# A change to a kernel

A Trainium2 kernel in raw Bass. Each change is traced through the code before it is run; then its result is given, and at the end why.

## The inputs

From the reference program:

~~~python
kernel_name = 'mk_perceiver_d1_seqx_r4_7771d5'
~~~

The reference program's inputs, by name, type and shape:

~~~text
x: float32 [64, 64, 256]
ctx_768: float32 [64, 256, 192]
L0_xattn_Wq: float32 [256, 1024]
L0_xattn_Wk: float32 [192, 1024]
L0_xattn_Wv: float32 [192, 1024]
L0_xattn_Wo: float32 [1024, 256]
L0_xattn_bo: float32 [256]
L0_attn_wq: float32 [1024, 256]
L0_attn_wk: float32 [1024, 256]
L0_attn_wv: float32 [1024, 256]
L0_attn_wo: float32 [256, 1024]
L0_ffn_router_kernel_DE: float32 [256, 8]
L0_ffn_kernel_gating_EDF: float32 [8, 256, 512]
L0_ffn_kernel_up_EDF: float32 [8, 256, 512]
L0_ffn_kernel_down_EFD: float32 [8, 512, 256]
~~~

## The kernel

This version passes the check below. Parts that the changes do not touch are left out, as marked.

~~~python
from contextlib import ExitStack
import concourse.bass as bass
from concourse import mybir
ALU = mybir.AluOpType
ACT = mybir.ActivationFunctionType
AX_X = mybir.AxisListType.X
F32 = mybir.dt.float32
F32R = mybir.dt.float32r
P = 128
HEAD = 64
FILLS = 9
EPS = 1e-5
MASKED = -1e30
DMA = 16
def wait(eng, sem, value):
    if isinstance(value, int) and value <= 0:
        return
    eng.wait_ge(sem, value)
def f32(ap):
    return ap.bitcast(F32)
def split_hi_act(nc, hi, src, scale=None):
    if scale is None:
        return nc.scalar.copy(hi, src)
    return nc.scalar.mul(hi, src, scale)
def round_pool(nc, hi, src, zero):
    return nc.gpsimd.tensor_tensor(hi, src, zero[:].to_broadcast(list(src.shape)), ALU.add)
def split_lo_dve(nc, lo, src, hi, scale=None):
    if scale is None:
        return nc.vector.tensor_tensor(lo, src, f32(hi), ALU.subtract)
    return nc.vector.scalar_tensor_tensor(out=lo, in0=src, scalar=scale, in1=f32(hi),
                                          op0=ALU.mult, op1=ALU.subtract)
# ... lines 32 to 37 left out
def layer_kernel(nc, x, ctx_t, wq, wk, wv, wo, bo, sq, sk, sv, so, router, w_gate, w_up, w_down, out):
    NTOK, D = x.shape
    TILES = NTOK // P
    DC = D // P
    _, C, TJ = ctx_t.shape
    J = TJ // 2
    REM = C - P
    E = wq.shape[1]
    PAIRS = E // P
    GROUPS = TILES // 2
    STEPS = TILES * PAIRS
    EXPERTS, _, F = w_gate.shape
    FC = F // P
    HALF = 512
    SCALE = HEAD ** -0.5
    assert REM == HEAD and DC == 2 and PAIRS == 8 and HALF == 2 * J and E == 2 * HALF
    with ExitStack() as root:
        def sem(name):
            return root.enter_context(nc.semaphore(name))
        def sbuf(stack, name, shape, dt=F32):
            return stack.enter_context(nc.sbuf_tensor(name, shape, dt))
        def psum(stack, name, shape=(P, HALF)):
            return stack.enter_context(nc.psum_tensor(name, list(shape), F32))
        x_sb = sbuf(root, "x_sb", [P, TILES, D])
        ident = sbuf(root, "ident", [P, P])
# ... lines 63 to 96 stand in the diff
            return dict(
                stats=sbuf(stack, f"ln_stats_{phase}", [P, 2, 6]),
                mv=sbuf(stack, f"ln_mv_{phase}", [P, 2, 2]),
                veps=sbuf(stack, f"ln_veps_{phase}", [P, 2]),
                rstd=sbuf(stack, f"ln_rstd_{phase}", [P, 2]),
                xn=sbuf(stack, f"ln_xn_{phase}", [P, 2, D]),
                gate=sbuf(stack, f"ln_gate_{phase}", [P, 1]), s_gate=sem(f"ln_gate_done_{phase}"),
                s_stats=sem(f"ln_stats_done_{phase}"), s_mv=sem(f"ln_mv_done_{phase}"),
                s_veps=sem(f"ln_veps_done_{phase}"), s_rstd=sem(f"ln_rstd_done_{phase}"),
                s_xn=sem(f"ln_xn_done_{phase}"))
        def ln_stats(dve, ln, g):
            wait(dve, ln["s_xn"], 2 * g)
            for u in range(2):
                nc.vector.bn_stats(ln["stats"][:, u, :], x_sb[:, 2 * g + u, :]).then_inc(ln["s_stats"], 1)
# ... lines 111 to 120 left out
        def ln_apply(dve, ln, g):
            dve.wait_ge(ln["s_rstd"], g + 1)
            for u in range(2):
                nc.vector.tensor_scalar(ln["xn"][:, u, :], x_sb[:, 2 * g + u, :], ln["mv"][:, u, 0:1],
                                        ln["rstd"][:, u:u + 1], ALU.subtract, ALU.mult).then_inc(ln["s_xn"], 1)
        SLOT_TILES = 2 * TILES + 2 * EXPERTS + 1
        assert SLOT_TILES % FILLS == 0
# ... lines 128 to 144 stand in the diff
                nc.gpsimd.memset(ident[:], 0.0).then_inc(s_const, 1)
                nc.gpsimd.memset(mask[:], 0.0).then_inc(s_const, 1)
                nc.gpsimd.memset(neg_half[:], -0.5).then_inc(s_const, 1)
                nc.gpsimd.memset(zero[:], 0.0).then_inc(s_const, 1)
                pool.wait_ge(s_const, 5)
                nc.gpsimd.affine_select(out=ident[:], in_=ident[:], compare_op=ALU.not_equal, fill=1.0, base=0,
                                        pattern=[[-1, P]], channel_multiplier=1).then_inc(s_const, 1)
                nc.gpsimd.affine_select(out=mask[:], in_=mask[:], compare_op=ALU.is_ge, fill=MASKED, base=0,
                                        pattern=[[0, 4], [-1, P]], channel_multiplier=1).then_inc(s_const, 1)
                pool.wait_ge(s_const, 7)
                nc.gpsimd.memset(mask[HEAD:P, :, 0:HEAD], MASKED).then_inc(s_const, 1)
                pool.wait_ge(s_const, 8)
        with ExitStack() as ph:
            bo_b = sbuf(ph, "bo_b", [P, D])
            wq_hi, wq_lo = pair_of(ph, "wq", DC * E)
# ... lines 160 to 173 stand in the diff
            cx_rem = sbuf(ph, "cx_rem", [P, 2, HALF], F32R)
            qbd_hi = sbuf(ph, "qbd_hi", [P, PAIRS, 4, P], F32R)
# ... lines 176 to 178 left out
            v_sb = sbuf(ph, "v_sb", [P, 4, E])
            p_sb = sbuf(ph, "p_sb", [P, 4, HALF])
            pt_sb = sbuf(ph, "pt_sb", [P, 2, HALF])
            ot_hi = sbuf(ph, "ot_hi", [P, PAIRS, P], F32R)
            ot_lo = sbuf(ph, "ot_lo", [P, PAIRS, P], F32R)
            xt_hi = sbuf(ph, "xt_hi", [P, DC, 2 * P], F32R)
            xt_lo = sbuf(ph, "xt_lo", [P, DC, 2 * P], F32R)
            nmax = sbuf(ph, "nmax", [P, 4, 2])
# ... lines 187 to 192 stand in the diff
            t_ps = psum(ph, "t_ps")
            o_ps = psum(ph, "o_ps")
            m_ps = psum(ph, "m_ps")
            y_ps = psum(ph, "y_ps")
            s_bo = sem("x_bo_loaded")
# ... lines 198 to 202 left out
            q_mm, q_hi_done, q_done = sem("x_q_mm"), sem("x_q_hi"), sem("x_q_split")
# ... lines 204 to 210 left out
            def run_tiles(eng, tile):
                for u in range(2):
                    tile(u, u, first=(u == 0), last=False, look=True)
                with eng.Fori(1, GROUPS - 1) as g:
                    for u in range(2):
                        tile(2 * g + u, u, first=False, last=False, look=True)
                for u in range(2):
                    tile(TILES - 2 + u, u, first=False, last=(u == 1), look=False)
                tile(TILES, 0, first=False, last=False, look=False, drain=True)
# ... lines 220 to 234 stand in the diff
            @block.gpsimd
            def _(pool):
                nc.gpsimd.memset(f32(qbd_hi[:]), 0.0).then_inc(s_zero, 1)
                nc.gpsimd.memset(f32(qbd_lo[:]), 0.0).then_inc(s_zero, 1)
                def split_part(t, u, part):
                    raw = ctx_raw[:, u]
                    if part == 0:
                        pool.wait_ge(s_raw[u], 3 * DMA * (t // 2 + 1))
# ... lines 243 to 250 left out
                def tile(t, u, first, last, look, drain=False):
                    for p in range(PAIRS):
# ... lines 253 to 262 left out
                        if p == 6 and not first:
                            pool.wait_ge(y_added, t)
                            if isinstance(t, int) and t == 1:
                                pool.wait_ge(s_bo, DMA)
# ... lines 267 to 273 left out
            def _(pe):
                def project_q(m, pair):
                    wait(pe, q_done, m)
                    c = slice(pair * P, (pair + 1) * P)
                    three_pass(pe, m_ps[:, 0:2 * P], [
                        x for d in range(DC) for x in hi_lo(wq_hi[:, d * E:][:, c], wq_lo[:, d * E:][:, c],
                                                            xt_hi[:, d, :], xt_lo[:, d, :])]).then_inc(q_mm, 1)
                def turn_x(g):
                    pe.wait_ge(ln["s_xn"], 2 * g + 2)
                    wait(pe, q_done, PAIRS * g)
                    for d in range(DC):
                        for u in range(2):
                            mm = pe.transpose(m_ps[:, (2 * d + u) * P:(2 * d + u + 1) * P],
                                              ln["xn"][:, u, d * P:(d + 1) * P], ident[:])
                    mm.then_inc(xt_mm, 1)
                def tile(t, u, first, last, look, drain=False):
                    for p in range(PAIRS):
# ... lines 291 to 296 stand in the diff
                            wait(pe, k_lo_done, n)
                            c0, c1 = slice(p * P, (p + 1) * P), slice(E + p * P, E + (p + 1) * P)
                            three_pass(pe, k_ps[:], hi_lo(wk_hi[:, c0], wk_lo[:, c0], cx_hi[:, u, :], cx_lo[:, u, :]) + [
                                (wk_hi[:, c1], cx_rem[:, u, :]), (wk_lo[:, c1], cx_rem[:, u, :])]).then_inc(k_mm, 1)
                        if (not first if p < LAG_S else cur):
                            q, uq = (p - 1) % PAIRS, (u if p else 1 - u)
                            wait(pe, k_lo_done, n)
                            if not drain:
                                wait(pe, q_done, PAIRS * (t // 2) + p if p else 0)
                            wait(pe, exp_done, n - 2)
                            for b in range(2):
                                keys = slice(b * J, (b + 1) * J)
                                mm = three_pass(pe, s_ps[1 - w][:, keys], hi_lo(
# ... lines 310 to 315 stand in the diff
                            project_q(PAIRS * (t // 2 + 1) + p - 1, p - 1)
                        if u == 0 and p == 0 and not first and cur:
                            project_q(PAIRS * (t // 2) + PAIRS - 1, PAIRS - 1)
                        if cur:
                            jt, half = p % 4, p // 4
                            wait(pe, v_done, n)
                            rows = slice(jt * P, (jt + 1) * P)
                            c0 = slice(half * HALF, (half + 1) * HALF)
                            c1 = slice(E + half * HALF, E + (half + 1) * HALF)
                            three_pass(pe, v_ps[:], hi_lo(cx_hi[:, u, rows], cx_lo[:, u, rows], wv_hi[:, c0], wv_lo[:, c0]) + [
                                (cx_rem[:, u, rows], wv_hi[:, c1]), (cx_rem[:, u, rows], wv_lo[:, c1])]).then_inc(v_mm, 1)
# ... lines 327 to 333 left out
                        if (not first if p < LAG_PV else cur):
# ... lines 335 to 339 left out
                            for b in range(2):
                                for j in range(2):
                                    k = 2 * b + j
                                    mm = pe.matmul(o_ps[:, (2 * w + b) * P:(2 * w + b + 1) * P],
                                                   v_sb[:, k, q * P:(q + 1) * P], pt_sb[:, w, k * P:(k + 1) * P],
# ... lines 345 to 362 stand in the diff
                return (ps[r, 0:2 * P].rearrange("p (b q) -> p b q", b=4), qbd[r, pair, :, h * HEAD:(h + 1) * HEAD])
            def diag(h, w):
# ... lines 365 to 370 left out
            def _(act):
                def q_hi(m, pair, used):
                    act.wait_ge(q_mm, m + 1)
                    wait(act, s_mm, used)
                    for h in range(2):
                        src, dst = heads(m_ps, qbd_hi, pair, h)
                        split_hi_act(nc, dst, src, SCALE).then_inc(q_hi_done, 1)
                def xt_hi_copy(g):
                    act.wait_ge(xt_mm, g + 1)
                    wait(act, q_mm, PAIRS * g)
                    split_hi_act(nc, xt_hi[:].rearrange("p d t -> p (d t)"), m_ps[:]).then_inc(xt_hi_done, 1)
                def tile(t, u, first, last, look, drain=False):
                    for p in range(PAIRS):
                        n = PAIRS * t + p
                        cur, w = not drain, p % 2
                        if cur:
                            act.wait_ge(k_mm, n + 1)
                            wait(act, s_mm, n - 1)
                            split_hi_act(nc, kt_hi[:, w, :], k_ps[:]).then_inc(k_hi_done, 1)
# ... lines 390 to 401 stand in the diff
                            q_hi(PAIRS * (t // 2) + PAIRS - 1, PAIRS - 1, n)
# ... lines 403 to 408 stand in the diff
                            if p >= LAG_PV:
# ... lines 410 to 421 stand in the diff
                def q_lo(m, pair):
                    dve.wait_ge(q_hi_done, 2 * m + 2)
                    for h in range(2):
                        src, dst = heads(m_ps, qbd_lo, pair, h)
                        _, hi = heads(m_ps, qbd_hi, pair, h)
                        lo = split_lo_dve(nc, dst, src, hi, SCALE)
                    lo.then_inc(q_done, 1)
                def xt_lo_copy(g):
                    dve.wait_ge(xt_hi_done, g + 1)
                    split_lo_dve(nc, xt_lo[:].rearrange("p d t -> p (d t)"), m_ps[:],
                                 xt_hi[:].rearrange("p d t -> p (d t)")).then_inc(xt_done, 1)
                def tile(t, u, first, last, look, drain=False):
                    for p in range(PAIRS):
                        n = PAIRS * t + p
                        cur, w = not drain, p % 2
                        if cur:
                            dve.wait_ge(k_hi_done, n + 1)
                            split_lo_dve(nc, kt_lo[:, w, :], k_ps[:], kt_hi[:, w, :]).then_inc(k_lo_done, 1)
                        if (not first if p < LAG_S else cur):
# ... lines 441 to 446 stand in the diff
                            q_lo(PAIRS * (t // 2) + PAIRS - 1, PAIRS - 1)
                        if (not first if p < LAG_T else cur):
                            dve.wait_ge(t_mm, n - 2)
                            wait(dve, pv_mm, n - 4)
                            nc.vector.tensor_copy(pt_sb[:, 1 - w, :], t_ps[:]).then_inc(t_done, 1)
# ... lines 452 to 454 left out
                        if w == 1 and (not first if p < LAG_PV else cur):
                            dve.wait_ge(ot_hi_done, PAIRS * t + p - 3)
                            q = (p - 4) % PAIRS
                            for h in range(2):
                                lo = split_lo_dve(nc, ot_part(ot_lo, h, q), diag(h, w), ot_part(ot_hi, h, q))
                            lo.then_inc(ot_done, 1)
                        if p == 5 and not first:
                            dve.wait_ge(y_mm, t)
                            nc.vector.tensor_tensor(x_sb[:, t - 1, :], y_ps[:, 0:D], x_sb[:, t - 1, :],
# ... lines 464 to 471 stand in the diff
                            wait(dve, xt_mm, t // 2 + 1)
                            ln_apply(dve, ln, t // 2 + 1)
# ... lines 474 to 495 stand in the diff
            qt_lo = sbuf(ph, "sqt_lo", [P, 2, 2 * P], F32R)
            kbd_hi = sbuf(ph, "skbd_hi", [P, 2, 2, 2, P], F32R)
            kbd_lo = sbuf(ph, "skbd_lo", [P, 2, 2, 2, P], F32R)
            v_sb = sbuf(ph, "sv_sb", [P, 2, E])
            sm_sb = sbuf(ph, "sm_sb", [P, 2, HALF])
            p_sb = sbuf(ph, "sp_sb", [P, 4, HALF])
            pt_sb = sbuf(ph, "spt_sb", [P, 2, HALF])
            ot_hi = sbuf(ph, "sot_hi", [P, PAIRS, 2 * P], F32R)
            ot_lo = sbuf(ph, "sot_lo", [P, PAIRS, 2 * P], F32R)
            nmax = sbuf(ph, "snmax", [P, 4, 4])
# ... lines 506 to 511 stand in the diff
            t_ps = psum(ph, "st_ps")
# ... lines 513 to 524 left out
            def run_groups(eng, group):
                for g in range(2):
                    group(g, g, first=(g == 0), look=True, look2=True)
                with eng.Fori(1, GROUPS // 2 - 1) as i:
                    for x in range(2):
                        group(2 * i + x, x, first=False, look=True, look2=True)
                for x in range(2):
# ... lines 532 to 537 stand in the diff
                nc.gpsimd.memset(f32(kbd_lo[:]), 0.0).then_inc(s_zero, 1)
                def group(g, x, first, look, look2=False, drain=False):
                    for p in range(PAIRS):
                        n = PAIRS * g + p
                        if p == 7 and look2:
                            ln_rstd(pool, ln, g + 2)
                        if (not first if p < LAG_NORM else not drain):
                            pool.wait_ge(rinv_done, n - 2)
                            prob = p_sb[:, (p - 3) % 4, :].rearrange("p (k j) -> p k j", k=4)
                            inv = rinv[:, (p - 3) % 4, :].unsqueeze(2).to_broadcast([P, 4, P])
                            nc.gpsimd.tensor_tensor(prob, prob, inv, ALU.mult).then_inc(norm_done, 1)
                for g in range(2):
                    ln_rstd(pool, ln, g)
                run_groups(pool, group)
            @block.tensor
            def _(pe):
                def turn_x(g):
                    pe.wait_ge(ln["s_xn"], 2 * g + 2)
                    wait(pe, v_done, 4 * g - 2)
                    for d in range(DC):
                        for u in range(2):
                            mm = pe.transpose(v_ps[:, (2 * d + u) * P:(2 * d + u + 1) * P],
                                              ln["xn"][:, u, d * P:(d + 1) * P], ident[:])
                    mm.then_inc(xt_mm, 1)
                def group(g, x, first, look, look2=False, drain=False):
                    for p in range(PAIRS):
                        n = PAIRS * g + p
# ... lines 565 to 570 stand in the diff
                                mm = three_pass(pe, qk_ps[w][:, i * 2 * P:(i + 1) * 2 * P], [
                                    o for d in range(DC) for o in hi_lo(
                                        hi[:, d * E + p * P:d * E + (p + 1) * P], lo[:, d * E + p * P:d * E + (p + 1) * P],
# ... lines 574 to 593 left out
                        if (not first if p < LAG_PV else cur):
# ... lines 595 to 600 left out
                            for u in range(2):
                                for h in range(2):
                                    k = 2 * u + h
                                    mm = pe.matmul(o_ps[h * HEAD:(h + 1) * HEAD, (2 * w2 + u) * P:(2 * w2 + u + 1) * P],
                                                   v_sb[:, u, q * P + h * HEAD:q * P + (h + 1) * HEAD],
                                                   pt_sb[:, w2, k * P:(k + 1) * P], start=True, stop=True)
                            mm.then_inc(pv_mm, 1)
                        if cur and w == 0:
# ... lines 609 to 614 stand in the diff
                                o for d in range(DC) for o in hi_lo(
                                    xt_hi[:, x, d, rows], xt_lo[:, x, d, rows],
                                    wv_hi[:, d * E + half * HALF:d * E + (half + 1) * HALF],
# ... lines 618 to 623 stand in the diff
                            for u in range(2):
                                tok = slice(u * P, (u + 1) * P)
# ... lines 626 to 638 left out
            def _(act):
                def xt_hi_copy(g, x):
                    act.wait_ge(xt_mm, g + 1)
                    wait(act, v_mm, 4 * (g - 1))
                    split_hi_act(nc, xt_hi[:, x].rearrange("p d t -> p (d t)"), v_ps[:]).then_inc(xt_hi_done, 1)
                def group(g, x, first, look, look2=False, drain=False):
                    for p in range(PAIRS):
                        n = PAIRS * g + p
                        cur, w = not drain, p % 2
                        if cur:
                            act.wait_ge(qk_mm, n + 1)
                            wait(act, s_mm, n - 1)
                            split_hi_act(nc, qt_hi[:, w, :], qk_ps[w][:, 0:2 * P], SCALE).then_inc(qk_hi_done, 1)
                            for h in range(2):
                                src, dst = k_part(kbd_hi, w, h)
                                split_hi_act(nc, dst, src).then_inc(qk_hi_done, 1)
                        if (not first if p < LAG_EXP else cur):
# ... lines 656 to 671 stand in the diff
                            act.wait_ge(pv_mm, n - 4)
                            if p >= LAG_PV:
                                wait(act, y_mm, g)
# ... lines 675 to 680 stand in the diff
            def _(dve):
                def xt_lo_copy(g, x):
                    dve.wait_ge(xt_hi_done, g + 1)
                    split_lo_dve(nc, xt_lo[:, x].rearrange("p d t -> p (d t)"), v_ps[:],
                                 xt_hi[:, x].rearrange("p d t -> p (d t)")).then_inc(xt_done, 1)
                def group(g, x, first, look, look2=False, drain=False):
                    for p in range(PAIRS):
                        n = PAIRS * g + p
                        cur, w = not drain, p % 2
                        if cur:
                            dve.wait_ge(qk_hi_done, 3 * n + 3)
                            split_lo_dve(nc, qt_lo[:, w, :], qk_ps[w][:, 0:2 * P], qt_hi[:, w, :], SCALE)
                            for h in range(2):
                                src, dst = k_part(kbd_lo, w, h)
                                lo = split_lo_dve(nc, dst, src, k_part(kbd_hi, w, h)[1])
                            lo.then_inc(qk_done, 1)
# ... lines 697 to 699 left out
                        if (not first if p < LAG_S else cur):
# ... lines 701 to 705 left out
                            nc.vector.tensor_reduce(nmax[:, (p - 1) % 4, :], sm_sb[:, 1 - w, :].rearrange("p (k j) -> p k j", k=4),
                                                    AX_X, ALU.max, negate=True).then_inc(max_done, 1)
                        if (not first if p < LAG_T else cur):
# ... lines 709 to 714 stand in the diff
                            q = (p - 5) % PAIRS
                            dve.wait_ge(ot_hi_done, PAIRS // 2 * g + (p - 4) // 2)
                            split_lo_dve(nc, ot_lo[:, q - 1:q + 1, :].rearrange("p a t -> p (a t)"), o_ps[:],
# ... lines 718 to 726 left out
                            ln_stats(dve, ln, g + 2)
                ln_stats(dve, ln, 0)
# ... lines 729 to 734 stand in the diff
    _, TILES, D = x_sb.shape
    DC = D // P
    GROUPS = TILES // 2
    EXPERTS, _, F = w_gate.shape
# ... lines 739 to 743 left out
    with ExitStack() as ph:
# ... lines 745 to 748 left out
        with ExitStack() as rt:
# ... lines 750 to 782 left out
            s_router, s_rz, s_rh, s_rl, s_const = sem("f_router"), sem("f_rz"), sem("f_rh"), sem("f_rl"), sem("f_const")
# ... lines 784 to 790 left out
            block = rt.enter_context(nc.Block())
            @block.sync
            def _(sp):
                sp.dma_start(r_raw[:], router.rearrange("(c p) e -> p c e", p=P)).then_inc(s_router, DMA)
                sp.wait_ge(s_router, DMA)
            @block.gpsimd
            def _(pool):
                nc.gpsimd.memset(half_pow[:], -0.5).then_inc(s_const, 1)
                nc.gpsimd.memset(f32(r_hi[:]), 0.0).then_inc(s_rz, 1)
                nc.gpsimd.memset(f32(r_lo[:]), 0.0).then_inc(s_rz, 1)
                pool.wait_ge(s_const, 1)
                pool.wait_ge(s_veps, 1)
                nc.gpsimd.tensor_tensor(rstd[:], veps[:], half_pow[:], ALU.pow).then_inc(s_rstd, 1)
                for e in range(EXPERTS):
                    nc.gpsimd.memset(rank[:, :, e:e + 1], float(EXPERTS - e)).then_inc(s_const, 1)
                nc.gpsimd.memset(ones[:], 1.0).then_inc(s_const, 1)
                pool.wait_ge(s_const, EXPERTS + 2)
                nc.gpsimd.affine_select(out=before[:], in_=ones[:], compare_op=ALU.is_gt, fill=0.0, base=0,
                                        pattern=[[1, P]], channel_multiplier=-1).then_inc(s_const, 1)
                pool.wait_ge(s_slots, 2)
                pool.wait_ge(s_fill, FILLS * DMA)
                for t in range(TILES):
                    for k in range(2):
                        pool.indirect_dma_start(
                            out=slots, out_offset=bass.IndirectOffsetOnAxis(ap=slot[k][:, t:t + 1], axis=0),
                            in_=xn_sb[:, t, :], in_offset=None).then_inc(s_scattered, DMA)
                pool.wait_ge(s_scattered, 2 * TILES * DMA)
            @block.tensor
            def _(pe):
                def turn_x(g):
                    pe.wait_ge(s_xn, 2 * g + 2)
                    wait(pe, xt_l, g - 1)
                    for d in range(DC):
                        for u in range(2):
                            mm = pe.transpose(xt_ps[g % 2][:, (2 * d + u) * P:(2 * d + u + 1) * P],
                                              xn_sb[:, 2 * g + u, d * P:(d + 1) * P], ident[:])
                    mm.then_inc(xt_mm, 1)
# ... lines 828 to 848 left out
                pe.wait_ge(s_const, EXPERTS + 3)
# ... lines 850 to 854 left out
            def _(act):
                act.wait_ge(s_router, DMA)
                act.wait_ge(s_rz, 2)
                nc.scalar.copy(r_hi[:, :, 0:EXPERTS], r_raw[:]).then_inc(s_rh, 1)
                for i in range(GROUPS + 1):
                    if i < GROUPS:
                        act.wait_ge(xt_mm, i + 1)
                        wait(act, lt_mm, i - 1)
                        split_hi_act(nc, xt_hi[:, i % 2].rearrange("p d t -> p (d t)"), xt_ps[i % 2][:]).then_inc(xt_h, 1)
# ... lines 864 to 873 left out
            def _(dve):
# ... lines 875 to 988 left out
            def _(sp):
                total = tile_count(sp)
                sp.dma_start(xs_sb[:], slots[0:P, :]).then_inc(s_xs, DMA)
                with sp.Fori(1, total + 1) as i:
                    sp.wait_ge(xt_mm, i)
                    sp.dma_start(xs_sb[:], slots[rows(i), :]).then_inc(s_xs, DMA)
                sp.wait_ge(s_xs, DMA * total + DMA)
                sp.sem_inc(s_ended, 1)
# ... lines 997 to 1016 left out
                def turn_x(i):
                    pe.wait_ge(s_xs, DMA * i + DMA)
                    wait(pe, xt_l, i)
                    for d in range(DC):
                        mm = pe.transpose(xt_ps[:, d * P:(d + 1) * P], xs_sb[:, d * P:(d + 1) * P], ident[:])
                    mm.then_inc(xt_mm, 1)
# ... lines 1023 to 1096 left out
                def xt_lo_copy(i):
                    dve.wait_ge(xt_h, i + 1)
                    split_lo_dve(nc, xt_lo[:], xt_ps[:, 0:D], xt_hi[:]).then_inc(xt_l, 1)
# ... lines 1100 to 1121 left out
        block = ph.enter_context(nc.Block())
        @block.gpsimd
        def _(pool):
            for t in range(TILES):
                wait(pool, s_sum, t - BUFS + 1)
                for k in range(2):
                    pool.indirect_dma_start(
                        out=y_sb[:, t % BUFS, k, :], out_offset=None, in_=slots,
                        in_offset=bass.IndirectOffsetOnAxis(ap=slot[k][:, t:t + 1], axis=0)).then_inc(s_y[t % BUFS], DMA)
        @block.vector
        def _(dve):
            def add(t, k):
                return nc.vector.scalar_tensor_tensor(
                    out=x_sb[:, t, :], in0=y_sb[:, t % BUFS, k, :], scalar=gate[k][:, t:t + 1], in1=x_sb[:, t, :],
                    op0=ALU.mult, op1=ALU.add)
            for t in range(TILES):
                dve.wait_ge(s_y[t % BUFS], 2 * DMA * (t // BUFS + 1))
                add(t, 0).then_inc(s_half, 1)
                dve.wait_ge(s_half, t + 1)
                add(t, 1).then_inc(s_sum, 1)
        @block.sync
        def _(sp):
            dram = out.rearrange("(t p) d -> p t d", p=P)
            for t in range(0, TILES, STORE):
                sp.wait_ge(s_sum, t + STORE)
                sp.dma_start(dram[:, t:t + STORE, :], x_sb[:, t:t + STORE, :]).then_inc(s_out, DMA)
            sp.wait_ge(s_out, TILES // STORE * DMA)
def kernel(**inputs):
# ... lines 1150 to 1154 left out
    B, S, D = x.shape
    _, J, C = a["ctx_768"].shape
# ... lines 1157 to 1177 left out
~~~

## The check

Each version is built for the chip and then run in the instruction-level simulator with its race detector on. The run must end, and the outputs must be finite and agree with the reference within bounds. A version can fail by a data race, a semaphore race, a deadlock, NaN or inf, wrong values, a read of memory that it has not written, or a refusal by the build. The simulator fills memory that was never written with NaN and refuses most reads of bytes that still belong to an earlier tile.

## Change 1, to the kernel above

~~~diff
--- before.py
+++ after.py
@@ -63,34 +63,29 @@
         mask = sbuf(root, "mask", [P, 4, P])
         neg_half = sbuf(root, "neg_half", [P, 2])
         zero = sbuf(root, "zero", [P, 1])
-        def load_weights(phase, jobs):
-            with ExitStack() as st:
-                stage = sbuf(st, f"stage_{phase}", [P, 2, 2048])
-                loaded = [sem(f"w_loaded_{phase}_{i}") for i in range(2)]
-                his = sem(f"w_hi_{phase}")
-                los = sem(f"w_lo_{phase}")
-                block = st.enter_context(nc.Block())
-                @block.sync
-                def _(sp):
-                    for n, (dmas, cols, hi, lo) in enumerate(jobs):
-                        wait(sp, los, n - 1)
-                        for (r0, r1, c0, c1, src) in dmas:
-                            dst = stage[r0:r1, n % 2, c0:c1]
-                            if len(src.shape) == 3:
-                                dst = dst.rearrange("p (c n) -> p c n", c=src.shape[1])
-                            sp.dma_start(dst, src).then_inc(loaded[n % 2], DMA)
-                def arrived(n):
-                    return DMA * sum(len(jobs[m][0]) for m in range(n % 2, n + 1, 2))
-                @block.scalar
-                def _(act):
-                    for n, (dmas, cols, hi, lo) in enumerate(jobs):
-                        act.wait_ge(loaded[n % 2], arrived(n))
-                        split_hi_act(nc, hi, stage[:, n % 2, 0:cols]).then_inc(his, 1)
-                @block.vector
-                def _(dve):
-                    for n, (dmas, cols, hi, lo) in enumerate(jobs):
-                        dve.wait_ge(his, n + 1)
-                        split_lo_dve(nc, lo, stage[:, n % 2, 0:cols], hi).then_inc(los, 1)
+        class Weights:
+            def __init__(self, phase, jobs):
+                self.jobs = jobs
+                self.loaded = [sem(f"w_loaded_{phase}_{i}") for i in range(len(jobs))]
+                self.his, self.los = sem(f"w_hi_{phase}"), sem(f"w_lo_{phase}")
+            def load(self, sp, n):
+                for dst, src in self.jobs[n][0]:
+                    sp.dma_start(dst, src).then_inc(self.loaded[n], DMA)
+            def split_hi(self, act, n):
+                dmas, stage, hi, lo = self.jobs[n]
+                act.wait_ge(self.loaded[n], DMA * len(dmas))
+                split_hi_act(nc, hi, stage).then_inc(self.his, 1)
+            def split_lo(self, dve, n):
+                dmas, stage, hi, lo = self.jobs[n]
+                dve.wait_ge(self.his, n + 1)
+                split_lo_dve(nc, lo, stage, hi).then_inc(self.los, 1)
+            def wait_split(self, eng, jobs):
+                eng.wait_ge(self.los, jobs)
+        def plain_jobs(w, hi, lo, stages):
+            w = w.rearrange("(c p) n -> p c n", p=P)
+            half = w.shape[1] // 2
+            return [([(st.rearrange("p (c n) -> p c n", c=half), w[:, i * half:(i + 1) * half, :])], st,
+                     hi[:, i * E:(i + 1) * E], lo[:, i * E:(i + 1) * E]) for i, st in enumerate(stages)]
         def pair_of(stack, name, cols):
             return (sbuf(stack, name + "_hi", [P, cols], F32R), sbuf(stack, name + "_lo", [P, cols], F32R))
         def ln_buffers(stack, phase):
@@ -128,17 +123,11 @@
         slots = nc.dram_tensor("slots", (SLOT_TILES * P, D), F32, kind="Internal").ap()
         blank = sbuf(root, "blank", [P, D])
         s_fill = sem("slots_filled")
-        s_x = sem("x_loaded")
+        s_x = [sem("x_first_loaded"), sem("x_rest_loaded")]
+        X_FIRST = 4
+        x_dram = x.rearrange("(t p) d -> p t d", p=P)
         s_const = sem("const_ready")
         with nc.Block() as block:
-            @block.sync
-            def _(sp):
-                sp.dma_start(x_sb[:], x.rearrange("(t p) d -> p t d", p=P)).then_inc(s_x, DMA)
-                sp.wait_ge(s_x, DMA)
-                sp.wait_ge(s_const, 1)
-                for n in range(FILLS):
-                    fill = slots.rearrange("(n t p) d -> n p t d", n=FILLS, p=P)[n]
-                    sp.dma_start(fill, blank[:].unsqueeze(1).to_broadcast([P, SLOT_TILES // FILLS, D])).then_inc(s_fill, DMA)
             @block.gpsimd
             def _(pool):
                 nc.gpsimd.memset(blank[:], 0.0).then_inc(s_const, 1)
@@ -160,14 +149,6 @@
             wk_hi, wk_lo = pair_of(ph, "wk", 2 * E)
             wv_hi, wv_lo = pair_of(ph, "wv", 2 * E)
             wo_hi, wo_lo = pair_of(ph, "wo", PAIRS * D)
-            def rows_192(w):
-                return [(0, P, 0, E, w[0:P, :]), (0, REM, E, 2 * E, w[P:C, :]), (REM, P, E, 2 * E, w[P:C, :])]
-            load_weights("x", [
-                ([(0, P, 0, DC * E, wq.rearrange("(c p) n -> p c n", p=P))], DC * E, wq_hi[:], wq_lo[:]),
-                (rows_192(wk), 2 * E, wk_hi[:], wk_lo[:]),
-                (rows_192(wv), 2 * E, wv_hi[:], wv_lo[:]),
-                ([(0, P, 0, PAIRS * D, wo.rearrange("(c p) n -> p c n", p=P))], PAIRS * D, wo_hi[:], wo_lo[:]),
-            ])
             ctx_raw = sbuf(ph, "ctx_raw", [P, 2, 2, HALF])
             cx_hi = sbuf(ph, "cx_hi", [P, 2, HALF], F32R)
             cx_lo = sbuf(ph, "cx_lo", [P, 2, HALF], F32R)
@@ -187,6 +168,16 @@
             rsum = sbuf(ph, "rsum", [P, 4, 2])
             rinv = sbuf(ph, "rinv", [P, 4, 2])
             ln = ln_buffers(ph, "x")
+            def jobs_192(w, hi, lo, stages):
+                return [([(stages[0], w[0:P, :])], stages[0], hi[:, 0:E], lo[:, 0:E]),
+                        ([(stages[1][0:REM], w[P:C, :]), (stages[1][REM:P], w[P:C, :])], stages[1],
+                         hi[:, E:2 * E], lo[:, E:2 * E])]
+            p_flat = p_sb[:].rearrange("p k j -> p (k j)")
+            weights = Weights("x", plain_jobs(wq, wq_hi, wq_lo, [v_sb[:, i, :] for i in range(2)])
+                              + jobs_192(wk, wk_hi, wk_lo, [v_sb[:, i, :] for i in range(2, 4)])
+                              + jobs_192(wv, wv_hi, wv_lo, [p_flat[:, i * E:(i + 1) * E] for i in range(2)])
+                              + plain_jobs(wo, wo_hi, wo_lo, [b.rearrange("p k j -> p (k j)") for b in (pt_sb[:], ctx_raw[:, 1])]))
+            Q_SPLIT, K_SPLIT, V_SPLIT, O_SPLIT = 2, 4, 6, 8
             k_ps = psum(ph, "k_ps")
             v_ps = psum(ph, "v_ps")
             s_ps = [psum(ph, f"s_ps{i}") for i in range(2)]
@@ -220,15 +211,25 @@
             block = ph.enter_context(nc.Block())
             @block.sync
             def _(sp):
-                sp.dma_start(bo_b[:], bo.partition_broadcast(P)).then_inc(s_bo, DMA)
                 def load(t, u):
                     wait(sp, s_ctx, 3 * (t - 1))
                     wait(sp, s_rem, t - 1)
                     sp.dma_start(ctx_raw[:, u, 0, :], ctx_t[t, 0:P, :]).then_inc(s_raw[u], DMA)
                     sp.dma_start(ctx_raw[0:REM, u, 1, :], ctx_t[t, P:C, :]).then_inc(s_raw[u], DMA)
                     sp.dma_start(ctx_raw[REM:P, u, 1, :], ctx_t[t, P:C, :]).then_inc(s_raw[u], DMA)
-                for t in range(2):
-                    load(t, t)
+                sp.dma_start(x_sb[:, 0:X_FIRST, :], x_dram[:, 0:X_FIRST, :]).then_inc(s_x[0], DMA)
+                for n in range(Q_SPLIT):
+                    weights.load(sp, n)
+                load(0, 0)
+                for n in range(Q_SPLIT, O_SPLIT):
+                    weights.load(sp, n)
+                weights.wait_split(sp, O_SPLIT)
+                load(1, 1)
+                sp.dma_start(x_sb[:, X_FIRST:, :], x_dram[:, X_FIRST:, :]).then_inc(s_x[1], DMA)
+                sp.dma_start(bo_b[:], bo.partition_broadcast(P)).then_inc(s_bo, DMA)
+                for n in range(FILLS):
+                    fill = slots.rearrange("(n t p) d -> n p t d", n=FILLS, p=P)[n]
+                    sp.dma_start(fill, blank[:].unsqueeze(1).to_broadcast([P, SLOT_TILES // FILLS, D])).then_inc(s_fill, DMA)
                 with sp.Fori(1, GROUPS) as g:
                     for u in range(2):
                         load(2 * g + u, u)
@@ -291,6 +292,8 @@
                         n = PAIRS * t + p
                         cur, w = not drain, p % 2
                         if cur:
+                            if p == 0 and first:
+                                weights.wait_split(pe, K_SPLIT)
                             if p == 0:
                                 pe.wait_ge(s_ctx, 3 * t + 3)
                                 pe.wait_ge(s_rem, t + 1)
@@ -310,6 +313,12 @@
                                     qbd_hi[:, q, 2 * uq + b, :], qbd_lo[:, q, 2 * uq + b, :],
                                     kt_hi[:, 1 - w, keys], kt_lo[:, 1 - w, keys]))
                             mm.then_inc(s_mm, 1)
+                        if first:
+                            project_q(p, p)
+                            if p == 0:
+                                weights.wait_split(pe, V_SPLIT)
+                        if p == 0 and u == 1 and isinstance(t, int) and look:
+                            turn_x(1)
                         if u == 1 and p and look:
                             if p == 1:
                                 pe.wait_ge(xt_done, t // 2 + 2)
@@ -345,18 +354,19 @@
                                                    start=(j == 0), stop=(j == 1))
                             mm.then_inc(pv_mm, 1)
                         if p == 4 and not first:
+                            if isinstance(t, int) and t == 1:
+                                weights.wait_split(pe, O_SPLIT)
                             pe.wait_ge(ot_done, PAIRS // 2 * t)
                             wait(pe, y_added, t - 1)
                             three_pass(pe, y_ps[:, 0:D], [
                                 x for q in range(PAIRS) for x in hi_lo(
                                     ot_hi[:, q, :], ot_lo[:, q, :], wo_hi[:, q * D:(q + 1) * D],
                                     wo_lo[:, q * D:(q + 1) * D])]).then_inc(y_mm, 1)
-                        if p == 4 and u == 0 and look:
+                        if p == 4 and u == 0 and look and not first:
                             turn_x(t // 2 + 1)
                 turn_x(0)
+                weights.wait_split(pe, Q_SPLIT)
                 pe.wait_ge(xt_done, 1)
-                for pair in range(PAIRS):
-                    project_q(pair, pair)
                 run_tiles(pe, tile)
             def heads(ps, qbd, pair, h):
                 r = slice(h * HEAD, (h + 1) * HEAD)
@@ -390,12 +400,24 @@
                         if (not first if p < LAG_S else cur):
                             act.wait_ge(max_done, n)
                             wait(act, t_mm, n - 4)
+                            if first and p == 1:
+                                weights.wait_split(act, V_SPLIT)
                             k = (p - 1) % 4
                             for b in range(2):
                                 ex = nc.scalar.activation(p_sb[:, k, b * J:(b + 1) * J], s_ps[1 - w][:, b * J:(b + 1) * J],
                                                           ACT.Exp, bias=nmax[:, k, b:b + 1], scale=1.0,
                                                           accum_out=rsum[:, k, b:b + 1])
                             ex.then_inc(exp_done, 1)
+                        if first:
+                            q_hi(p, p, 0)
+                            if p == 0:
+                                weights.split_hi(act, K_SPLIT)
+                                weights.split_hi(act, K_SPLIT + 1)
+                            if p == 2:
+                                weights.split_hi(act, V_SPLIT)
+                                weights.split_hi(act, V_SPLIT + 1)
+                        if p == 0 and u == 1 and isinstance(t, int) and look:
+                            xt_hi_copy(1)
                         if u == 1 and p and look:
                             q_hi(PAIRS * (t // 2 + 1) + p - 1, p - 1, n)
                         if u == 0 and p == 0 and not first and cur:
@@ -403,6 +425,8 @@
                         if cur:
                             act.wait_ge(v_mm, n + 1)
                             wait(act, pv_mm, PAIRS * t - (4 if p < 4 else 0))
+                            if first and p == 0:
+                                weights.wait_split(act, K_SPLIT)
                             nc.scalar.copy(v_sb[:, p % 4, p // 4 * HALF:(p // 4 + 1) * HALF], v_ps[:]).then_inc(v_done, 1)
                         if w == 1 and (not first if p < LAG_PV else cur):
                             act.wait_ge(pv_mm, n - 3)
@@ -410,12 +434,12 @@
                                 wait(act, y_mm, t)
                             for h in range(2):
                                 split_hi_act(nc, ot_part(ot_hi, h, (p - 4) % PAIRS), diag(h, w)).then_inc(ot_hi_done, 1)
-                        if p == 4 and u == 0 and look:
+                        if p == 4 and u == 0 and look and not first:
                             xt_hi_copy(t // 2 + 1)
                 xt_hi_copy(0)
+                for n in range(K_SPLIT):
+                    weights.split_hi(act, n)
                 act.wait_ge(s_zero, 2)
-                for pair in range(PAIRS):
-                    q_hi(pair, pair, 0)
                 run_tiles(act, tile)
             @block.vector
             def _(dve):
@@ -441,6 +465,16 @@
                             dve.wait_ge(s_mm, n)
                             nc.vector.tensor_reduce(nmax[:, (p - 1) % 4, :], s_ps[1 - w][:].rearrange("p (b j) -> p b j", b=2),
                                                     AX_X, ALU.max, negate=True).then_inc(max_done, 1)
+                        if first:
+                            q_lo(p, p)
+                            if p == 0:
+                                weights.split_lo(dve, K_SPLIT)
+                                weights.split_lo(dve, K_SPLIT + 1)
+                            if p == 2:
+                                weights.split_lo(dve, V_SPLIT)
+                                weights.split_lo(dve, V_SPLIT + 1)
+                        if p == 0 and u == 1 and isinstance(t, int) and look:
+                            xt_lo_copy(1)
                         if u == 1 and p and look:
                             q_lo(PAIRS * (t // 2 + 1) + p - 1, p - 1)
                         if u == 0 and p == 0 and not first and cur:
@@ -464,8 +498,10 @@
                                                     ALU.add).then_inc(y_added, 1)
                         if p == 6 and not last and not drain:
                             rem_lo(t + 1, 1 - u)
-                        if p == 4 and u == 0 and look:
+                        if p == 4 and u == 0 and look and not first:
                             xt_lo_copy(t // 2 + 1)
+                        if p == 7 and u == 1 and isinstance(t, int) and look:
+                            dve.wait_ge(s_x[1], DMA)
                         if p == 0 and u == 0 and look:
                             ln_stats(dve, ln, t // 2 + 1)
                         if p == 2 and u == 0 and look:
@@ -474,22 +510,22 @@
                 def rem_lo(t, u):
                     dve.wait_ge(s_ctx, 3 * t + 2)
                     split_lo_dve(nc, cx_rem[REM:P, u, :], ctx_raw[REM:P, u, 1, :], cx_rem[REM:P, u, :]).then_inc(s_rem, 1)
+                dve.wait_ge(s_x[0], DMA)
                 ln_stats(dve, ln, 0)
                 ln_apply(dve, ln, 0)
+                xt_lo_copy(0)
+                for n in range(Q_SPLIT):
+                    weights.split_lo(dve, n)
                 rem_lo(0, 0)
-                xt_lo_copy(0)
+                for n in range(Q_SPLIT, K_SPLIT):
+                    weights.split_lo(dve, n)
                 dve.wait_ge(s_zero, 2)
-                for pair in range(PAIRS):
-                    q_lo(pair, pair)
                 run_tiles(dve, tile)
         with ExitStack() as ph:
             wq_hi, wq_lo = pair_of(ph, "sq", DC * E)
             wk_hi, wk_lo = pair_of(ph, "sk", DC * E)
             wv_hi, wv_lo = pair_of(ph, "sv", DC * E)
             wo_hi, wo_lo = pair_of(ph, "so", PAIRS * D)
-            load_weights("s", [([(0, P, 0, 2048, w.rearrange("(c p) n -> p c n", p=P))], 2048, hi[:], lo[:])
-                               for w, hi, lo in ((sq, wq_hi, wq_lo), (sk, wk_hi, wk_lo),
-                                                 (sv, wv_hi, wv_lo), (so, wo_hi, wo_lo))])
             xt_hi = sbuf(ph, "sxt_hi", [P, 2, DC, 2 * P], F32R)
             xt_lo = sbuf(ph, "sxt_lo", [P, 2, DC, 2 * P], F32R)
             qt_hi = sbuf(ph, "sqt_hi", [P, 2, 2 * P], F32R)
@@ -506,6 +542,14 @@
             rsum = sbuf(ph, "srsum", [P, 4, 4])
             rinv = sbuf(ph, "srinv", [P, 4, 4])
             ln = ln_buffers(ph, "s")
+            stage = sbuf(ph, "s_stage", [P, 2 * E])
+            p_flat = p_sb[:].rearrange("p k j -> p (k j)")
+            flat_halves = lambda a: [a[:, i * E:(i + 1) * E] for i in range(2)]
+            weights = Weights("s", plain_jobs(sq, wq_hi, wq_lo, flat_halves(p_flat))
+                              + plain_jobs(sk, wk_hi, wk_lo, [b[:].rearrange("p k j -> p (k j)") for b in (sm_sb, pt_sb)])
+                              + plain_jobs(sv, wv_hi, wv_lo, [v_sb[:, i, :] for i in range(2)])
+                              + plain_jobs(so, wo_hi, wo_lo, flat_halves(stage[:])))
+            Q_SPLIT, K_SPLIT, V_SPLIT, O_SPLIT = 2, 4, 6, 8
             qk_ps = [psum(ph, f"sqk_ps{i}") for i in range(2)]
             v_ps = psum(ph, "sv_ps")
             s_ps = [psum(ph, f"ss_ps{i}") for i in range(2)]
@@ -532,6 +576,10 @@
                     group(GROUPS - 2 + x, x, first=False, look=(x == 0))
                 group(GROUPS, 0, first=False, look=False, drain=True)
             block = ph.enter_context(nc.Block())
+            @block.sync
+            def _(sp):
+                for n in range(O_SPLIT):
+                    weights.load(sp, n)
             @block.gpsimd
             def _(pool):
                 nc.gpsimd.memset(f32(kbd_hi[:]), 0.0).then_inc(s_zero, 1)
@@ -565,6 +613,8 @@
                         cur, w = not drain, p % 2
                         if cur:
                             if p == 0:
+                                if first:
+                                    weights.wait_split(pe, K_SPLIT)
                                 pe.wait_ge(xt_done, g + 1)
                             wait(pe, qk_done, n - 1)
                             for i, (hi, lo) in enumerate(((wq_hi, wq_lo), (wk_hi, wk_lo))):
@@ -609,6 +659,8 @@
                             half, u = p // 4, p // 2 % 2
                             rows = slice(u * P, (u + 1) * P)
                             wait(pe, v_done, 4 * g + p // 2)
+                            if p == 0 and first:
+                                weights.wait_split(pe, V_SPLIT)
                             if p == 4 and look:
                                 pe.wait_ge(xt_done, g + 2)
                             three_pass(pe, v_ps[:], [
@@ -618,6 +670,8 @@
                                     wv_lo[:, d * E + half * HALF:d * E + (half + 1) * HALF])]).then_inc(v_mm, 1)
                         if w == 1 and (cur if p > LAG_PV + 1 else not first):
                             r = (p - 7) % PAIRS // 2
+                            if first:
+                                weights.wait_split(pe, O_SPLIT)
                             pe.wait_ge(ot_done, PAIRS // 2 * g + (p - 7) // 2 + 1)
                             if r == 0:
                                 wait(pe, y_added, g)
@@ -656,16 +710,23 @@
                             act.wait_ge(max_done, n - 1)
                             wait(act, t_mm, n - 5)
                             s = (p - 2) % 4
+                            if first and p == 2:
+                                weights.wait_split(act, Q_SPLIT)
                             for k in range(4):
                                 ex = nc.scalar.activation(p_sb[:, s, k * P:(k + 1) * P], sm_sb[:, w, k * P:(k + 1) * P],
                                                           ACT.Exp, bias=nmax[:, s, k:k + 1], scale=1.0,
                                                           accum_out=rsum[:, s, k:k + 1])
                             ex.then_inc(exp_done, 1)
+                        if first and p in (0, 3):
+                            for i in range(2):
+                                weights.split_hi(act, (K_SPLIT if p == 0 else V_SPLIT) + i)
                         if p == 3 and look:
                             xt_hi_copy(g + 1, 1 - x)
                         if cur and w == 0:
                             act.wait_ge(v_mm, 4 * g + p // 2 + 1)
                             wait(act, pv_mm, PAIRS * g - (4 if p < 4 else 0))
+                            if first and p == 0:
+                                weights.wait_split(act, V_SPLIT)
                             nc.scalar.copy(v_sb[:, p // 2 % 2, p // 4 * HALF:(p // 4 + 1) * HALF], v_ps[:]).then_inc(v_done, 1)
                         if w == 0 and (not first if p < LAG_PV else cur):
                             q = (p - 5) % PAIRS
@@ -675,6 +736,8 @@
                             split_hi_act(nc, ot_hi[:, q - 1:q + 1, :].rearrange("p a t -> p (a t)"),
                                          o_ps[:]).then_inc(ot_hi_done, 1)
                 xt_hi_copy(0, 0)
+                for n in range(K_SPLIT):
+                    weights.split_hi(act, n)
                 act.wait_ge(s_zero, 2)
                 run_groups(act, group)
             @block.vector
@@ -709,6 +772,9 @@
                             dve.wait_ge(t_mm, n - 3)
                             wait(dve, pv_mm, n - 5)
                             nc.vector.tensor_copy(pt_sb[:, w, :], t_ps[:]).then_inc(t_done, 1)
+                        if first and p in (0, 3):
+                            for i in range(2):
+                                weights.split_lo(dve, (K_SPLIT if p == 0 else V_SPLIT) + i)
                         if p == 3 and look:
                             xt_lo_copy(g + 1, 1 - x)
                         if w == 0 and (not first if p < LAG_PV else cur):
@@ -729,6 +795,8 @@
                 ln_apply(dve, ln, 0)
                 xt_lo_copy(0, 0)
                 ln_stats(dve, ln, 1)
+                for n in range(K_SPLIT):
+                    weights.split_lo(dve, n)
                 run_groups(dve, group)
         moe(nc, root, sem, sbuf, psum, x_sb, ident, router, w_gate, w_up, w_down, slots, s_fill, out)
 def moe(nc, root, sem, sbuf, psum, x_sb, ident, router, w_gate, w_up, w_down, slots, s_fill, out):
~~~

### Trace

1. Hunks in order.
- `load_weights` (own block, own `stage`) becomes class `Weights`: one `loaded` semaphore per job, shared `his` and `los`, stages borrowed from phase buffers.
- `s_x` becomes a pair. The x load and the slot fills leave the first block.
- Phase x: stages are `v_sb`, `p_sb`, `pt_sb` and `ctx_raw[:, 1]`. SP gets a new load order.
- PE: `wait_split` calls are added, `project_q(p, p)` moves inside tile 0, and `turn_x(1)` moves from t=0 p=4 to t=1 p=0. `qbd_*`, `m_ps` and `q_done` are touched.
- ACT and DVE: matching moves of `q_hi`, `q_lo`, `xt_hi_copy(1)` and `xt_lo_copy(1)`, the splits, and a DVE wait on `s_x[1]`.
- Phase s: the same scheme over `p_sb`, `sm_sb`, `pt_sb`, `v_sb` and a new `s_stage`.

2. Are the fills from `blank` still ordered after its memset, now that `sp.wait_ge(s_const, 1)` is gone? Pool passes `pool.wait_ge(s_const, 5)` in the first block, and the fills sit in a later block. The scatter side still has `pool.wait_ge(s_fill, FILLS * DMA)`.

3. Who covers x? `dve.wait_ge(s_x[0], DMA)` precedes `ln_stats(dve, ln, 0)`, which reads tiles 0 and 1. At t=0, `ln_stats` of group 1 reads tiles 2 and 3, inside `X_FIRST = 4`. Group 2 is read at t=2 p=0, and DVE waits for `s_x[1]` at t=1 p=7. In the `Fori` t is not an int, and in the last pair `look` is False, so the wait occurs once. Covered.

4. Shapes. `plain_jobs(wq)` has c=2, half 1, and each stage is [P, 1024]. For `wo`, c=8, half 4, and 4*256 = 1024. `p_sb` flattens to 2048 columns, hence two stages. `pt_sb` and `ctx_raw[:, 1]` give 1024 each. `jobs_192` fills rows 0:64 and 64:128 of its second stage, so all 128 rows are written. `len(dmas)` is 1 or 2 and `arrived` matches, since each job has its own semaphore.

5. Stage reuse in phase x.
- `v_sb` (jobs 0 to 3): the ACT copy at p=0 follows `wait_split(act, K_SPLIT)`, los >= 4.
- `p_sb` (jobs 4, 5): the exp at p=1 follows los >= 6.
- `pt_sb` (job 6): DVE runs `split_lo` at p=2 and first writes `pt_sb` afterwards, in the LAG_T step of p=3, once `q_lo(3, 3)` has waited for `q_hi_done` >= 8, which ACT raises behind `max_done` >= 3. ACT's read comes earlier through `his`.
- `ctx_raw[:, 1]` (job 7): `load(1, 1)` follows `wait_split(sp, 8)`.

All four are ordered.

6. Deadlock in tile 0? PE p=0 needs los >= 4, which the ACT and DVE preludes provide, and `rem_lo(0, 0)` needs `load(0, 0)`, issued after jobs 0 and 1. PE then does K and `project_q(0, 0)` and waits for los >= 6. ACT meanwhile does k_hi, `q_hi(0)` and splits 4 and 5; DVE does k_lo, `q_lo(0)` and splits 4 and 5. None of that needs PE's V product. Splits 6 and 7 at p=2 need score 1 and `q_mm` 3, both ahead of any transposed tile. Pool may block on tile 1's context until los = 8, but no printed wait up to that point needs normalised probabilities. No cycle appears; Pool lines 243 to 262 are left out.

7. Now `q_done`, whose preludes were removed. In the score step PE waits `PAIRS * (t // 2) + p if p else 0`. At t=0: p=1 reads pair 0 with q_done >= 1, and p=7 reads pair 6 with q_done >= 7. At t=1 p=0, q = 7 and uq = 0, and the value is 0, so `wait` emits nothing. Pair 7 needs q_done >= 8.

8. What gave 8 before? `turn_x(1)` at t=0 p=4 did `wait(pe, q_done, PAIRS * g)` = 8, ahead of t=1. After the change `turn_x(1)` is at t=1 p=0, placed after the score's `mm.then_inc(s_mm, 1)`. The same wait for 8 now comes after the read it used to protect. `project_q(7, 7)` at t=0 p=7 waits only for q_done >= 7.

9. Does another wait imply `q_lo(7, 7)`? At n=8 PE waits `k_lo_done` >= 8. DVE raises it to 8 at step 7 in the k_lo split, the first thing in that step. `q_lo(7, 7)` stands later in step 7, after the max. So that wait stops short of it. `exp_done` >= 6 is ACT step 6. For `q_hi(7)`, ACT raises `k_hi_done` before the exp and `q_hi` in step 7, so it is not implied either. The V product of step 7 waits v_done >= 7, ACT step 6.

10. Could the transpose or PV steps of n=7 cover it? DVE's step n waits `t_mm` >= n - 2, so its step 7 copy brings `t_done` to 5, while PV at PE step 7 makes `pv_mm` 4 (ACT waits `pv_mm` >= n - 3) and needs only four copies, reached at DVE step 6. `s_rem` >= 2 is set by `rem_lo(1, 1)` at DVE p=6. `s_ctx` >= 6 comes through Pool lines that are left out; Pool would cover the gap only if its last part waited on something DVE did late in step 7, and nothing printed shows that.

11. Do middle and last trips share the gap? For t=2g, pair 7 is projected at p=0, and later `k_lo_done` waits at p=2 and beyond imply DVE has left step p=0, because `q_lo` there precedes the next step's k_lo. Thus t=3 p=0 is fine, and so is the last pair. Only the new tile 0 placement, where pair 7 is projected in the immediately preceding step, is exposed.

12. The access pair is: DVE writes `qbd_lo[:, 7]` and ACT writes `qbd_hi[:, 7]` at step 7, and PE reads `qbd_hi[:, q, 2 * uq + b, :]` and `qbd_lo` with q=7 at t=1 p=0. The engines are independent and meet only through semaphores, as the Trainium skill's architecture overview states. In time the q split may well finish first, since V, transpose, PV and K products intervene, but nothing orders it.

13. Rest, briefly. `xt_hi_copy(1)` waits q_mm >= 8 before overwriting `xt_hi`, and PE at t=1 p=1 waits xt_done >= 2: ordered. In phase s, `p_sb` reuse follows los >= 2, `v_sb` follows los >= 6, and `sm_sb` and `pt_sb` are first overwritten behind DVE's waits for `s_mm` and `t_mm`, which PE raises only after los >= 4. `wo` follows los >= 8 at p=7. `s_stage` adds 8 KiB to a phase lighter than phase x.

14. Weighing: the only open fault is the unordered read of pair 7's q block at the tile 0 to tile 1 boundary. The likeliest outcome is a race report there; the residual doubt is an ordering through the unseen Pool lines.

Verdict before the run: it fails with a data race (chance of passing: 14 in 100).

### Result

The version failed with a data race.

~~~text
RaceCondition: Single-core race (core 0)
WRITE(qbd_hi) without proper synchronization with prior op READ(qbd_hi) which is PE instruction #218, but this WRITE is only synchronized with PE instructions through #197.
Prior Instruction I-679 :  PE Matmult out=[dt.float32@s_ps1_set:[[512, 128], [1, 256]]] in=[dt.float32r@kt_lo_set+512:[[1024, 128], [1, 256]], dt.float32r@qbd_hi_set+3584:[[4096, 128], [1, 128]]] start_tensor_calc=False stop_tensor_calc=True tile_size=(128, 128) tile_position=(0, 0) 
Current Instruction I-2599 : ACT Activation wait:S[x_q_mm]>=8 out=[dt.float32r@qbd_hi_set+3584:[[4096, 64], [128, 4], [1, 64]]] in=[dt.float32@m_ps_set:[[512, 64], [1, 256]], 0, 0.125, 0] func=ActivationFunctionType.Identity  update:S[x_q_hi]++1
~~~

## Trying a fix

Steps 7 and 8 of the trace found this. Offset 3584 is pair 7 (7 * 4 * 128) of `qbd_hi`: PE #218 reads it at t=1 p=0, while I-2599, after `x_q_mm` >= 8, is synchronized only through #197. The score's `else 0` must become a `q_done` wait.

~~~diff
--- before.py
+++ after.py
@@ -306,5 +306,5 @@
                             wait(pe, k_lo_done, n)
                             if not drain:
-                                wait(pe, q_done, PAIRS * (t // 2) + p if p else 0)
+                                wait(pe, q_done, PAIRS * (t // 2) + p if p else PAIRS * (t // 2 + u))
                             wait(pe, exp_done, n - 2)
                             for b in range(2):
~~~

At t=1 p=0 PE now waits for `q_done` >= 8, raised by DVE after both `q_hi` halves, so `qbd_hi` and `qbd_lo` are complete before the read. ACT and DVE reach pair 7 in step 7 without this score, so no cycle arises. At t=3 the count is 16, projected at t=2 p=0; even tiles ask for a count already passed. A fault in weight staging or phase s could still be hidden, though the printed waits there hold. Chance of passing: 85 in 100.

The patched version passed the check.

The run confirms that the new count lets this check pass; the patched version was not run on a chip. The patch cures the fault: at t=1, p=0 PE waits for `q_done` >= 8. At even tiles and later odd ones the new wait at p=0 asks for counts that printed code already orders, so it is redundant there. By the printed code, a wait of 8 at t=1 alone would also do.

## Why change 1 failed

The rule is in the code: a score product on PE may read a q pair only when both splits of that pair are ordered before it, by its own `q_done` wait or by another wait that implies the same. Before the change, `wait(pe, q_done, PAIRS * g)` in `turn_x(1)` at t=0, p=4 asked for 8 and so covered the score at t=1, p=0, whose own value is 0. The change puts that wait behind the score, and no other wait ahead of the score implies the count.

A chip would be exposed too, since its engines meet only through semaphores (the Trainium skill's architecture overview) and tile 0's last scores could be taken from a q block not yet written.

The trace in hindsight. The verdict before the run was right. Steps 7 to 9 decided it: the zero wait at t=1 p=0, the moved wait for 8, and `k_lo_done` raised before the q split. Step 4 names `arrived`, which the change deletes; the wait it should name is `act.wait_ge(self.loaded[n], DMA * len(dmas))`, and its conclusion stands.

Step 12 guessed that "the q split may well finish first"; in the simulator's run the message shows the opposite order, with PE's read prior and ACT's write current. Step 10 leaned on left-out Pool lines; the report settles that nothing unseen ordered ACT's write with this read. Step 6 leaned on them too, for the absence of a deadlock, and there it is the patched version's pass that bears it out.

The patched version's pass agrees in the simulator with steps 3, 5, 6 and 13: x arrival, stage reuse, no deadlock, and the `xt_hi` overwrite. It does not test step 11, that only the tile 0 to tile 1 boundary was exposed, because the patch adds a wait at the later boundaries as well; that step rests on the printed code.

To carry over. When a prologue's products move into the first loop trip, or a step holding a wait moves later, list every read and write that the old wait covered and recount each, above all an access in the next trip whose own wait value is 0.
